# Hand-over of the PSUM banks from the text-value projection to the first group's attention-value phase on the tensor queue

A Trainium2 kernel in raw Bass, reviewed for correctness before it was run.

## The reference

~~~python
import numpy as np
import jax
import jax.numpy as jnp
def _softmax(x, axis=-1):
    return jax.nn.softmax(x, axis=axis)
def _gelu(x):
    return jax.nn.gelu(x, approximate=True)
def _silu(x):
    return jax.nn.silu(x)
def _sigmoid(x):
    return jax.nn.sigmoid(x)
def _layernorm(x, axis=-1, eps=1e-05):
    m = jnp.mean(x, axis=axis, keepdims=True)
    v = jnp.var(x, axis=axis, keepdims=True)
    return (x - m) / jnp.sqrt(v + eps)
def _scatter_add(tgt, idx, src, axis=0):
    return tgt.at[idx].add(src)
def _segment_sum(src, seg, n):
    return jax.ops.segment_sum(src, seg, n)
kernel_name = 'mk_xattn_seq_d1_seqx_r2_f6096f'
def setup_inputs(seed: int=0):
    np.random.seed(seed)
    _w = jnp.asarray
    def _rec_inputs():
        import jax
        import jax.numpy as jnp
        _rk = jax.random.key(seed)
        x = -0.000296 + 1 * jax.random.normal(jax.random.fold_in(_rk, 1), (8, 1024, 640), jnp.float32)
        _lenS = 1024 - jax.random.randint(jax.random.fold_in(_rk, 7), (8,), 0, max(1, 1024 // 4) + 1, jnp.int32)
        _lenS2 = 64 - jax.random.randint(jax.random.fold_in(_rk, 8), (8,), 0, max(1, 64 // 4) + 1, jnp.int32)
        _ctx_2048P = jax.random.normal(jax.random.fold_in(_rk, 11), (8, 16, 1024), jnp.float32)
        _ctx_2048c = jax.random.dirichlet(jax.random.fold_in(_rk, 511), 0.3 * jnp.ones((16,), jnp.float32), (8, 64))
        _ctx_2048t = jnp.einsum('bsk,bkd->bsd', _ctx_2048c, _ctx_2048P)
        _ctx_2048t = _ctx_2048t * jax.lax.rsqrt(jnp.mean(jnp.square(_ctx_2048t)) + 1e-12) * 0.953939
        ctx_2048 = 0.00118529 + 0.99962 * (_ctx_2048t + 0.3 * jax.random.normal(jax.random.fold_in(_rk, 611), (8, 64, 1024), jnp.float32))
        fside_Bx4x4_0 = jax.random.uniform(jax.random.fold_in(_rk, 12), (8, 4, 4), jnp.float32, 0.0, 0.981965)
        return (x, ctx_2048, fside_Bx4x4_0)
    x, ctx_2048, fside_Bx4x4_0 = _rec_inputs()
    def _L0_xattn_setup():
        import jax, jax.numpy as jnp
        import numpy as np
        HEADS = 20
        NUM_IP_TOKENS = 4
        NUM_DUMMY_TOKENS = 4
        IP_SCALE = 1.0
        ASPECT_RATIO = 1.0
        NEG = -10000.0
        def _grid_hw(seq_len, aspect_ratio):
            width = int((seq_len / aspect_ratio) ** 0.5)
            height = seq_len // width
            while width * height != seq_len:
                if width * height < seq_len:
                    width += 1
                else:
                    width -= 1
                height = seq_len // width
            return (height, width)
        def _sdpa(q, k, v, mask=None):
            dh = q.shape[-1]
            scores = jnp.einsum('bhqd,bhkd->bhqk', q, k) / jnp.sqrt(jnp.asarray(dh, q.dtype))
            if mask is not None:
                scores = scores + mask
            probs = jax.nn.softmax(scores, axis=-1)
            return jnp.einsum('bhqk,bhkd->bhqd', probs, v)
        def _split_heads(x, heads):
            b, l, d = x.shape
            return x.reshape(b, l, heads, d // heads).transpose(0, 2, 1, 3)
        def _merge_heads(x):
            b, h, l, dh = x.shape
            return x.transpose(0, 2, 1, 3).reshape(b, l, h * dh)
        def _ip_mask(bbox, batch_size, seq_len, dtype):
            M = bbox.shape[1]
            height, width = _grid_hw(seq_len, ASPECT_RATIO)
            x = jnp.linspace(0.0, 1.0, width, dtype=dtype)
            y = jnp.linspace(0.0, 1.0, height, dtype=dtype)
            yg, xg = jnp.meshgrid(y, x, indexing='ij')
            xg = xg.reshape(-1)
            yg = yg.reshape(-1)
            x1, y1, x2, y2 = (bbox[..., 0:1], bbox[..., 1:2], bbox[..., 2:3], bbox[..., 3:4])
            inside = (xg >= x1) & (xg <= x2) & (yg >= y1) & (yg <= y2)
            ip_mask = jnp.where(inside, 0.0, NEG).astype(dtype)
            ip_mask = jnp.transpose(ip_mask, (0, 2, 1))[:, None]
            ip_mask = jnp.repeat(ip_mask, NUM_IP_TOKENS // M, axis=-1)
            dummy = jnp.where(jnp.any(inside, axis=1), NEG, 0.0).astype(dtype)
            dummy = jnp.repeat(dummy[:, None, :, None], NUM_DUMMY_TOKENS, axis=-1)
            return jnp.concatenate([dummy, ip_mask], axis=-1)
        key = jax.random.key(seed)
        ks = jax.random.split(key, 12)
        B, S, D, C = (4, 2048, 640, 1024)
        text_len, M = (77, 4)
        hidden_states = jax.random.normal(ks[0], (B, S, D), jnp.float32)
        encoder_hidden_states = jax.random.normal(ks[1], (B, text_len + NUM_IP_TOKENS + NUM_DUMMY_TOKENS, C), jnp.float32)
        p1 = jax.random.uniform(ks[2], (B, M, 2), jnp.float32)
        p2 = jax.random.uniform(ks[3], (B, M, 2), jnp.float32)
        bbox = jnp.concatenate([jnp.minimum(p1, p2), jnp.maximum(p1, p2)], axis=-1)
        s = 0.02
        w_q = jax.random.normal(ks[4], (D, D), jnp.float32) * s
        w_k = jax.random.normal(ks[5], (C, D), jnp.float32) * s
        w_v = jax.random.normal(ks[6], (C, D), jnp.float32) * s
        w_k_ip = jax.random.normal(ks[7], (C, D), jnp.float32) * s
        w_v_ip = jax.random.normal(ks[8], (C, D), jnp.float32) * s
        w_out = jax.random.normal(ks[9], (D, D), jnp.float32) * s
        b_out = jnp.zeros((D,), jnp.float32)
        return {'hidden_states': hidden_states, 'encoder_hidden_states': encoder_hidden_states, 'bbox': bbox, 'w_q': w_q, 'w_k': w_k, 'w_v': w_v, 'w_k_ip': w_k_ip, 'w_v_ip': w_v_ip, 'w_out': w_out, 'b_out': b_out}
    _L0_xattn_all = _L0_xattn_setup()
    _L0_xattn_in = {k: v for k, v in _L0_xattn_all.items() if k in ('w_q', 'w_k', 'w_v', 'w_k_ip', 'w_v_ip', 'w_out', 'b_out')}
    del _L0_xattn_all
    return {'x': x, 'ctx_2048': ctx_2048, 'fside_Bx4x4_0': fside_Bx4x4_0, 'L0_xattn_w_q': _L0_xattn_in['w_q'], 'L0_xattn_w_k': _L0_xattn_in['w_k'], 'L0_xattn_w_v': _L0_xattn_in['w_v'], 'L0_xattn_w_k_ip': _L0_xattn_in['w_k_ip'], 'L0_xattn_w_v_ip': _L0_xattn_in['w_v_ip'], 'L0_xattn_w_out': _L0_xattn_in['w_out'], 'L0_xattn_b_out': _L0_xattn_in['b_out']}
def reference(x, ctx_2048, fside_Bx4x4_0, L0_xattn_w_q, L0_xattn_w_k, L0_xattn_w_v, L0_xattn_w_k_ip, L0_xattn_w_v_ip, L0_xattn_w_out, L0_xattn_b_out):
    import jax
    import jax.numpy as jnp
    def _L0_xattn_ref(hidden_states, encoder_hidden_states, bbox, w_q, w_k, w_v, w_k_ip, w_v_ip, w_out, b_out):
        import jax, jax.numpy as jnp
        import numpy as np
        HEADS = 20
        NUM_IP_TOKENS = 4
        NUM_DUMMY_TOKENS = 4
        IP_SCALE = 1.0
        ASPECT_RATIO = 1.0
        NEG = -10000.0
        def _grid_hw(seq_len, aspect_ratio):
            width = int((seq_len / aspect_ratio) ** 0.5)
            height = seq_len // width
            while width * height != seq_len:
                if width * height < seq_len:
                    width += 1
                else:
                    width -= 1
                height = seq_len // width
            return (height, width)
        def _sdpa(q, k, v, mask=None):
            dh = q.shape[-1]
            scores = jnp.einsum('bhqd,bhkd->bhqk', q, k) / jnp.sqrt(jnp.asarray(dh, q.dtype))
            if mask is not None:
                scores = scores + mask
            probs = jax.nn.softmax(scores, axis=-1)
            return jnp.einsum('bhqk,bhkd->bhqd', probs, v)
        def _split_heads(x, heads):
            b, l, d = x.shape
            return x.reshape(b, l, heads, d // heads).transpose(0, 2, 1, 3)
        def _merge_heads(x):
            b, h, l, dh = x.shape
            return x.transpose(0, 2, 1, 3).reshape(b, l, h * dh)
        def _ip_mask(bbox, batch_size, seq_len, dtype):
            M = bbox.shape[1]
            height, width = _grid_hw(seq_len, ASPECT_RATIO)
            x = jnp.linspace(0.0, 1.0, width, dtype=dtype)
            y = jnp.linspace(0.0, 1.0, height, dtype=dtype)
            yg, xg = jnp.meshgrid(y, x, indexing='ij')
            xg = xg.reshape(-1)
            yg = yg.reshape(-1)
            x1, y1, x2, y2 = (bbox[..., 0:1], bbox[..., 1:2], bbox[..., 2:3], bbox[..., 3:4])
            inside = (xg >= x1) & (xg <= x2) & (yg >= y1) & (yg <= y2)
            ip_mask = jnp.where(inside, 0.0, NEG).astype(dtype)
            ip_mask = jnp.transpose(ip_mask, (0, 2, 1))[:, None]
            ip_mask = jnp.repeat(ip_mask, NUM_IP_TOKENS // M, axis=-1)
            dummy = jnp.where(jnp.any(inside, axis=1), NEG, 0.0).astype(dtype)
            dummy = jnp.repeat(dummy[:, None, :, None], NUM_DUMMY_TOKENS, axis=-1)
            return jnp.concatenate([dummy, ip_mask], axis=-1)
        B, S, D = hidden_states.shape
        residual = hidden_states
        end_pos = encoder_hidden_states.shape[1] - (NUM_IP_TOKENS + NUM_DUMMY_TOKENS)
        text = encoder_hidden_states[:, :end_pos]
        ip_h = encoder_hidden_states[:, end_pos:]
        q = _split_heads(hidden_states @ w_q, HEADS)
        k = _split_heads(text @ w_k, HEADS)
        v = _split_heads(text @ w_v, HEADS)
        out_text = _sdpa(q, k, v)
        out_text = _merge_heads(out_text)
        mask_ip = _ip_mask(bbox, B, S, hidden_states.dtype)
        k_ip = _split_heads(ip_h @ w_k_ip, HEADS)
        v_ip = _split_heads(ip_h @ w_v_ip, HEADS)
        out_ip = _merge_heads(_sdpa(q, k_ip, v_ip, mask=mask_ip))
        out = out_text + IP_SCALE * out_ip
        out = out @ w_out + b_out
        out = out + residual
        return out
    x = _L0_xattn_ref(x, ctx_2048, fside_Bx4x4_0, L0_xattn_w_q, L0_xattn_w_k, L0_xattn_w_v, L0_xattn_w_k_ip, L0_xattn_w_v_ip, L0_xattn_w_out, L0_xattn_b_out)
    return x
_drawn_inputs = setup_inputs
def setup_inputs(seed=0):
    import zlib
    import numpy as np
    out = dict(_drawn_inputs(seed))
    spreads = {'L0_xattn_b_out': (0.0, 0.1)}
    factors = {'L0_xattn_w_k': 2.785}
    for name, (base, spread) in spreads.items():
        noise = np.random.default_rng([zlib.crc32(name.encode()), seed]).standard_normal(out[name].shape)
        drawn = base * np.exp(spread * noise) if base else spread * noise
        out[name] = jnp.asarray(drawn.astype(out[name].dtype))
    for name, factor in factors.items():
        out[name] = (out[name] * factor).astype(out[name].dtype)
    return out
~~~

## The kernel before

This version passed the check below.

Parts that the change does not touch are left out, as marked.

~~~python
from contextlib import ExitStack
import concourse.bass as bass
from concourse import mybir
F32 = mybir.dt.float32
F32R = mybir.dt.float32r
ACT = mybir.ActivationFunctionType
ALU = mybir.AluOpType
AX = mybir.AxisListType
P = 128
HEADS, DH = 20, 32
NIP = 8
BOXES = 4
NEG = -10000.0
GRID = 32
GQ = 512
GT = GQ // P
LINE = 64
RING = 4
LOADS = 7
WRING = 5
Q_AHEAD = 2
def attention_kernel(nc, xT_dram, textT, ipT, bbox, w_q, w_k, w_v, w_k_ip, w_v_ip, w_out, b_out, grid_x, grid_y, outT):
    B, D, S = xT_dram.shape
    C, TT = textT.shape
    TI = ipT.shape[1]
    NTEXT = TT // B
    KEYS = NTEXT + NIP
    KD, KC = D // P, C // P
    GPB = S // GQ
    NG = B * GPB
    TPB = S // P
    HPT = P // DH
    PAIRS = HEADS // 2
    HP = P // 2
    CW = HPT * KEYS
    SW = HEADS * KEYS
    UNITS = GT * SW // 512
    BLOCKS = -(-TT // P)
    TAIL = TT - (BLOCKS - 1) * P
    SCALE = float(DH) ** -0.5
    x_half = xT_dram.rearrange("b (k p) (h q) -> h b p k q", p=P, q=GQ)
    out_half = outT.rearrange("b (m p) (h q) -> h b m p q", p=P, q=GQ)
    k_scratch = nc.dram_tensor("k_scratch", (P, B, KD * KEYS), F32).ap()
    v_scratch = nc.dram_tensor("v_scratch", (TT, D), F32).ap()
    v_ip_scratch = nc.dram_tensor("v_ip_scratch", (TI, D), F32).ap()
    whole = ExitStack()
    with whole:
        def sb(name, shape, dt=F32, stack=whole):
            return stack.enter_context(nc.sbuf_tensor(name, shape, dt))
        def sem(name):
            return whole.enter_context(nc.semaphore(name))
        bank = [whole.enter_context(nc.psum_tensor(f"bank{i}", [P, 512], F32)) for i in range(8)]
# ... lines 53 to 126 left out
        SPANS = ((0, NTEXT), (NTEXT, KEYS))
# ... lines 128 to 257 left out
        v_ip_moved, v_ip_added = sem("v_ip_moved"), sem("v_ip_added")
        v_tail_moved, v_text_act, v_text_dve = sem("v_tail_moved"), sem("v_text_act"), sem("v_text_dve")
        mask_step, v_stored, k_stored = sem("mask_step"), sem("v_stored"), sem("k_stored")
        def wait_lo(eng, name, k):
# ... lines 262 to 266 left out
        K_IP_BANKS = ((5, 0, D // 2), (6, D // 2, D))
        V_IP_BANKS = ((6, 0, D // 2), (7, D // 2, D))
        WIDE, NARROW = 416, D - 416
# ... lines 270 to 286 left out
        with nc.Block() as block:
            @block.sync
            def _(sp):
# ... lines 290 to 318 left out
                sp.wait_ge(v_text_act, 1)
                sp.wait_ge(v_text_dve, 1)
                for h in range(2):
                    sp.dma_start(v_raw[h * KEYS:h * KEYS + NTEXT, :], v_text[0:NTEXT, 0, :]).then_inc(v_raw_loaded, 16)
                    sp.dma_start(v_raw[h * KEYS + NTEXT:(h + 1) * KEYS, :], v_ip[0:NIP, :]).then_inc(v_raw_loaded, 16)
                sp.dma_start(v_ip_scratch, v_ip[:]).then_inc(v_stored, 16)
                sp.wait_ge(v_text_act, 2)
                sp.wait_ge(v_text_dve, 6)
                sp.dma_start(v_scratch[0:(BLOCKS - 1) * P, :].rearrange("(i p) d -> p i d", p=P), v_text[:, 0:BLOCKS - 1, :]).then_inc(v_stored, 16)
                sp.dma_start(v_scratch[(BLOCKS - 1) * P:TT, :], v_text[0:TAIL, BLOCKS - 1, :]).then_inc(v_stored, 16)
# ... lines 329 to 436 left out
            def _(act):
# ... lines 438 to 523 left out
                act.wait_ge(v_text_ready, 3 * BLOCKS // 2)
                act.wait_ge(v_text_dve, BLOCKS - 1)
                for i, at, c0, c1 in v_pieces(BLOCKS - 1):
                    nc.scalar.activation(v_tail_lo[:, c0:c1], bank[i][TAIL:P, at:at + c1 - c0], ACT.Copy).then_inc(v_tail_moved, 1)
# ... lines 528 to 606 left out
            def _(dve):
# ... lines 608 to 678 left out
                sums(dve, 0, 2)
                lo_chunk(behind[3])
                sums(dve, 0, 3)
                x_lo_part(dve, 1, 1, 2)
                lo_chunk(behind[4])
                x_lo_part(dve, 1, 1, 3)
                for c in behind[5:]:
                    lo_chunk(c)
                x_lo_part(dve, 1, 1, 4)
                out_chunks = [c for c in mine if c >= WO0]
                lo_chunk(out_chunks[0])
                for n, (i, c0, c1) in enumerate(V_IP_BANKS):
                    dve.wait_ge(v_ip_moved, n + 1)
                    nc.vector.tensor_tensor(v_ip[:, c0:c1], bank[i][0:TI, 0:c1 - c0], v_ip_lo[:, c0:c1], ALU.add).then_inc(v_ip_added, 1)
                lo_chunk(out_chunks[1])
                for i in range(BLOCKS - 1):
                    dve.wait_ge(v_text_ready, 2 if i < 2 else 5)
                    for bk, at, c0, c1 in reversed(v_pieces(i)):
                        if c1 - c0 == NARROW or i == BLOCKS - 2:
                            nc.vector.tensor_copy(v_text[:, i, c0:c1], bank[bk][:, at:at + c1 - c0]).then_inc(v_text_dve, 1)
                for n, (i, at, c0, c1) in enumerate(v_pieces(BLOCKS - 1)):
                    dve.wait_ge(v_tail_moved, n + 1)
                    nc.vector.tensor_tensor(v_text[0:TAIL, BLOCKS - 1, c0:c1], bank[i][0:TAIL, at:at + c1 - c0], v_tail_lo[:, c0:c1], ALU.add).then_inc(v_text_dve, 1)
                for c in out_chunks[2:]:
                    lo_chunk(c)
                q_lo_part(dve, 1, 0)
                dve.wait_ge(v_text_ready, 3 * BLOCKS // 2)
                def pT_part(g, p):
                    dve.wait_ge(pT_hi_done, PAIRS * g + p + 1)
                    nc.vector.tensor_tensor(pT_lo[:, p % 2, :], t_bank[p % 2][:], pT_hi[:, p % 2, :].bitcast(F32), ALU.subtract).then_inc(pT_lo_done, 1)
                def add_pv(g, p):
                    m, own = p // 2, own_rows(p)[0]
                    if p % 2 == 0:
                        wait(dve, oT_lo_done, KD * g + max(m - 1, 0))
                    dve.wait_ge(pv_moved, PAIRS * g + p + 1)
                    nc.vector.tensor_tensor(o_raw[own, m % 2, :], v_bank[p % 2][own, :], pv_part[own, :], ALU.add).then_inc(pv_added, 1)
                def output(g, u, m, banks=l_bank):
                    if m == 0:
                        dve.wait_ge(res_done, KD * (g + 1))
                    dve.wait_ge(out_ready, KD * g + m + 1)
                    r = res[:, u, m, :]
                    nc.vector.tensor_tensor(r, banks[m % len(banks)][:], r, ALU.add).then_inc(out_done, 1)
                def v_lo_part(b):
                    dve.wait_ge(v_lo_zeroed, 1)
                    for j in range(2):
                        dve.wait_ge(v_hi_built, 2 * b + j + 1)
                        nc.vector.tensor_tensor(v_head(v_parts, 1, j), v_own(j), v_head(v_parts, 0, j).bitcast(F32), ALU.subtract).then_inc(v_built, 1)
                def softmax(g, u, b, more, shared=0):
                    def split_x(k0, k1):
                        if more:
                            for k in range(k0, k1):
                                x_lo_part(dve, g + 1, 1 - u, k)
                    for t in range(GT):
                        maxima(dve, g, t)
                        if t == 2:
                            split_x(0, 2)
                    output(g - 1, 1 - u, 0)
                    if shared:
                        sums(dve, g, 0)
                        dve.wait_ge(max_done, GT * (g + 1))
                        subtract_top(nc.vector, GT - 1).then_inc(last_max_subbed, 1)
                        for t in range(1, GT):
                            if t < 3:
                                output(g - 1, 1 - u, t)
                            sums(dve, g, t)
                        dve.wait_ge(inv_done, GT * (g + 1))
                        scale_by_inv(nc.vector, GT - 1).then_inc(last_prob_done, 1)
                        for m in range(3, KD):
                            output(g - 1, 1 - u, m)
                        return
                    for t in range(GT):
                        split_x(t + 2, min(t + 3, KD))
                        if t in (1, 2):
                            output(g - 1, 1 - u, t + 1)
                        sums(dve, g, t)
                        if t not in (1, 2):
                            output(g - 1, 1 - u, t + 1)
                    if u == 0:
                        v_lo_part(b)
                    elif more:
                        k_lo_part(dve, b + 1)
                    if more:
                        for m in range(Q_AHEAD):
                            q_lo_part(dve, g + 1, m)
                def values(g, more, build=False):
                    pT_part(g, 0)
                    if build:
                        v_lo_part(0)
                    pT_part(g, 1)
                    if build:
                        dve.wait_ge(v_stored, 48)
                    for s in range(KD):
                        if more:
                            for m in q_finished(s):
                                q_lo_part(dve, g + 1, m)
                        for p in (2 * s, 2 * s + 1):
                            add_pv(g, p)
                            if p + 2 < PAIRS:
                                pT_part(g, p + 2)
                def group(g, u, b, more, shared=0):
                    softmax(g, u, b, more, shared)
                    values(g, more)
                nc.vector.memset(v_parts[:, :, 1, :].bitcast(F32), 0.0).then_inc(v_lo_zeroed, 1)
                q_lo_part(dve, 1, 1)
                values(0, True, True)
                group(1, 1, 0, True)
                with dve.Fori(1, B - 1) as b:
                    group(2 * b, 0, b, True)
                    group(2 * b + 1, 1, b, True)
                group(NG - 2, 0, B - 1, True)
                group(NG - 1, 1, B - 1, False, 1)
                for m in range(KD):
                    output(NG - 1, 1, m, last_banks)
            @block.tensor
            def _(pe):
                def text_keys(k):
                    hi, lo = place("k", k)
                    pe.wait_ge(w_hi_done, chunks.index(("k", k)) + 1)
                    pe.wait_ge(ctx_hi_done, k + 1)
                    for m in range(KD):
                        nc.tensor.matmul(bank[m][:, 0:TT], hi[:, m * P:(m + 1) * P], ctxT_hi[:, k, :], start=k == 0, stop=False)
                    wait_lo(pe, "k", k)
                    for m in range(KD):
                        nc.tensor.matmul(bank[m][:, 0:TT], lo[:, m * P:(m + 1) * P], ctxT_hi[:, k, :], start=False, stop=False)
                    pe.wait_ge(ctx_lo_done, k + 1)
                    for m in range(KD):
                        ins = nc.tensor.matmul(bank[m][:, 0:TT], hi[:, m * P:(m + 1) * P], ctxT_lo[:, k, :], start=False, stop=k == KC - 1)
                        if k == KC - 1:
                            ins.then_inc(k_text_ready, 1)
                    if k < KC - 1:
                        ins.then_inc(key_w_used, 1)
                def ip_tokens(name, k, banks, used, ready):
                    hi, lo = place(name, k)
                    pe.wait_ge(w_hi_done, chunks.index((name, k)) + 1)
                    pe.wait_ge(toks_lo_done, k + 1)
                    toks = ipT_parts[:, k, :, :].rearrange("p s t -> p (s t)")
                    for i, c0, c1 in banks:
                        nc.tensor.matmul(bank[i][:, 0:c1 - c0], toks, hi[:, c0:c1], start=k == 0, stop=False)
                    wait_lo(pe, name, k)
                    for i, c0, c1 in banks:
                        ins = nc.tensor.matmul(bank[i][:, 0:c1 - c0], toks, lo[:, c0:c1], start=False, stop=k == KC - 1)
                        if k == KC - 1:
                            ins.then_inc(ready, 1)
                    if k < KC - 1:
                        ins.then_inc(used, 1)
                def text_values(k):
                    wait_lo(pe, "v", k)
                    hi, lo = place("v", k)
                    for n in (2, 3, 0, 1) if k < KC - 1 else range(BLOCKS):
                        if k == 0 and n % 2 == 0:
                            pe.wait_ge(score_copied, UNITS if n == 0 else UNITS - 2)
                        for i, at, c0, c1 in v_pieces(n):
                            first = k == 0 and at == 0
                            last = k == KC - 1 and not (n % 2 == 0 and c0 > 0)
                            dst = bank[i][:, at:at + c1 - c0]
                            if n < BLOCKS - 1:
                                toks = slice(n * P, (n + 1) * P)
                                ins = three(dst, ctxT_hi[:, k, toks], ctxT_lo[:, k, toks], hi[:, c0:c1], lo[:, c0:c1], first, last)
                            else:
                                toks = tails[:, k, :, :].rearrange("p s t -> p (s t)")
                                nc.tensor.matmul(dst, toks, hi[:, c0:c1], start=first, stop=False)
                                ins = nc.tensor.matmul(dst, toks, lo[:, c0:c1], start=False, stop=last)
                            if last:
                                ins.then_inc(v_text_ready, 1)
                    if k < KC - 1:
                        ins.then_inc(value_w_used, 1)
                pe.wait_ge(ident_made, 1)
                for n in range(16):
                    nc.tensor.transpose(bank[7][:, 0:P], ident[:], ident[:])
                for name, k in key_chunks:
                    if name == "k":
                        text_keys(k)
                    else:
                        ip_tokens("k_ip", k, K_IP_BANKS, key_w_used, k_ip_ready)
                for m in range(KD):
                    if m == 1:
                        pe.wait_ge(k_ip_added, 2)
                    elif m > 1:
                        pe.wait_ge(q_lo_done, m - 1)
                    for k in range(KD):
                        if m == 0:
                            wait_lo(pe, "q", k)
                        q_steps(pe, 0, m, k, k + 1)
                    if m == 0:
                        pe.wait_ge(ident_made, 1)
                        pe.wait_ge(k_ip_added, 2)
                        for n in range(KD):
                            ins = nc.tensor.transpose(bank[5][:, n * TI:(n + 1) * TI], k_ip[:, n * P:(n + 1) * P], ident[0:TI, 0:TI])
                        ins.then_inc(k_ipT_ready, 1)
                for n in range(UNITS):
                    score_unit(pe, 0, n, 0, True)
                for k in range(KC):
                    if k == 0:
                        pe.wait_ge(q_lo_done, KD)
                    ip_tokens("v_ip", k, V_IP_BANKS, value_w_used, v_ip_ready)
                    text_values(k)
                pe.wait_ge(v_ip_added, len(V_IP_BANKS))
                for m in range(Q_AHEAD):
                    q_steps(pe, 1, m)
                pe.wait_ge(v_text_act, 2)
                pe.wait_ge(v_text_dve, 6)
                def p_transpose(g, p, shared):
                    if p < 2:
                        pe.wait_ge(score_copied, UNITS * (g + 1))
                    else:
                        pe.wait_ge(pT_lo_done, PAIRS * g + p - 1)
                    for t in range(GT):
                        if p == 0 and shared and t == GT - 1:
                            pe.wait_ge(last_prob_done, shared)
                        elif p == 0:
                            pe.wait_ge(prob_done, GT * g + t + 1)
                        src = prob[:, t * SW + p * P:t * SW + (p + 1) * P]
                        ins = nc.tensor.transpose(t_bank[p % 2][:, t * P:(t + 1) * P], src, ident[:])
                    ins.then_inc(pT_ready, 1)
                def pv_pair(g, p, b, new_batch):
                    if p == 0 and new_batch:
                        pe.wait_ge(v_built, 2 * (b + 1))
                    wait(pe, pv_added, PAIRS * g + max(p - 1, 0))
                    pe.wait_ge(pT_lo_done, PAIRS * g + p + 1)
                    v = v_parts[:, p, :, :].rearrange("p s c -> p (s c)")
                    nc.tensor.matmul(v_bank[p % 2][:], v, pT_hi[:, p % 2, :], start=True, stop=False)
                    nc.tensor.matmul(v_bank[p % 2][:], v, pT_lo[:, p % 2, :], start=False, stop=True).then_inc(pv_ready, 1)
                def out_tile(g, m):
                    if m >= 2:
                        pe.wait_ge(out_done, KD * g + m - 1)
                    else:
                        pe.wait_ge(q_lo_done, KD * (g + 2))
                    cols = slice(m * P, (m + 1) * P)
                    for k in range(KD):
                        if m == 0:
                            pe.wait_ge(oT_lo_done, KD * g + k + 1)
                        ins = three(l_bank[m % 2][:], wo_hi[:, k, cols], wo_lo[:, k, cols], oT_hi[:, k, :], oT_lo[:, k, :], k == 0, k == KD - 1)
                    ins.then_inc(out_ready, 1)
                def last_out(m, k):
                    g = NG - 1
                    pe.wait_ge(oT_lo_done, KD * g + k + 1)
                    if k == 0 and m < 2:
                        pe.wait_ge(out_done, KD * g)
                    elif k == 0 and m == KD - 1:
                        pe.wait_ge(pT_lo_done, PAIRS * (g + 1) - 1)
                    cols = slice(m * P, (m + 1) * P)
                    ins = three(last_banks[m][:], wo_hi[:, k, cols], wo_lo[:, k, cols], oT_hi[:, k, :], oT_lo[:, k, :], k == 0, k == KD - 1)
                    if k == KD - 1:
                        ins.then_inc(out_ready, 1)
                def scores(g, b, new_batch, more):
                    for n in range(UNITS):
                        score_unit(pe, g, n, b, new_batch)
                    for m in range(KD):
                        out_tile(g - 1, m)
                    if more:
                        for m in range(Q_AHEAD):
                            wait(pe, out_done, KD * g - (1 if m == 0 else 0))
                            q_steps(pe, g + 1, m)
                def values(g, b, new_batch, more, shared=0):
                    p_transpose(g, 0, shared)
                    p_transpose(g, 1, shared)
                    for s in range(KD):
                        if more:
                            for m, k in q_slot(s):
                                if k == 0:
                                    pe.wait_ge(q_lo_done, KD * (g + 1) + m - 1)
                                q_steps(pe, g + 1, m, k, k + 1)
                        for p in (2 * s, 2 * s + 1):
                            pv_pair(g, p, b, new_batch)
                            if p + 2 < PAIRS:
                                p_transpose(g, p + 2, shared)
                        if shared and s:
                            for m in range(KD - 1):
                                last_out(m, s - 1)
                def group(g, b, new_batch, more, shared=0):
                    scores(g, b, new_batch, more)
                    values(g, b, new_batch, more, shared)
                values(0, 0, True, True)
                pe.wait_ge(w_lo_done[0], len(dve_chunks))
                group(1, 0, False, True)
                with pe.Fori(1, B - 1) as b:
                    group(2 * b, b, True, True)
                    group(2 * b + 1, b, False, True)
                group(NG - 2, B - 1, True, True)
                group(NG - 1, B - 1, False, False, 1)
                for k in range(KD - 1):
                    last_out(KD - 1, k)
                for m in range(KD):
                    last_out(m, KD - 1)
_WEIGHTS = ["L0_xattn_w_q", "L0_xattn_w_k", "L0_xattn_w_v", "L0_xattn_w_k_ip", "L0_xattn_w_v_ip", "L0_xattn_w_out"]
def kernel(**inputs):
    import numpy as np
    import concourse.bacc as bacc
    from concourse.bass_utils import run_bass_kernel_spmd
    x, ctx = np.asarray(inputs["x"]), np.asarray(inputs["ctx_2048"])
    width, seq = ctx.shape[2], x.shape[1]
    text = ctx.shape[1] - NIP
    line = np.arange(GRID, dtype=np.float32) * np.float32(1.0 / (GRID - 1))
    n = np.arange(seq).reshape(seq // P, P).T
    laid_out = {
        "xT": x.transpose(0, 2, 1),
        "textT": ctx[:, :text].transpose(2, 0, 1).reshape(width, -1),
        "ipT": ctx[:, text:].transpose(2, 0, 1).reshape(width, -1),
        "bbox": np.asarray(inputs["fside_Bx4x4_0"]),
        **{w: np.asarray(inputs[w]) for w in _WEIGHTS},
        "b_out": np.asarray(inputs["L0_xattn_b_out"]).reshape(-1, P).T,
        "grid_x": line[n[:, 0:1] % GRID],
        "grid_y": line[n // GRID],
    }
    nc = bacc.Bacc("TRN2", target_bir_lowering=False, num_devices=1)
    arrays, args = {}, []
    for name, a in laid_out.items():
        a = np.ascontiguousarray(a)
        arrays[f"in_{name}"] = a
        args.append(nc.dram_tensor(f"in_{name}", a.shape, mybir.dt.from_np(a.dtype), kind="ExternalInput").ap())
    args.append(nc.dram_tensor("outT", (x.shape[0], x.shape[2], x.shape[1]), F32, kind="ExternalOutput").ap())
    attention_kernel(nc, *args)
    r = run_bass_kernel_spmd(nc, [arrays], core_ids=[0])
    return np.ascontiguousarray(r.results[0]["outT"].transpose(0, 2, 1))
~~~

## The change

The tensor queue finishes the text-value and IP-value projections, runs the first two query tiles of group 1, then begins group 0's probability transposes and value matmuls. Before it reuses the projection banks it waits for the evacuation to SBUF, which the scalar and vector engines share. The change trims that hand-over to one wait on `v_text_act` and leaves the rest of the ordering to the waits inside `p_transpose`, `q_steps` and `pv_pair`.

~~~diff
--- before.py
+++ after.py
@@ -875,9 +875,8 @@
                 pe.wait_ge(v_ip_added, len(V_IP_BANKS))
                 for m in range(Q_AHEAD):
                     q_steps(pe, 1, m)
                 pe.wait_ge(v_text_act, 2)
-                pe.wait_ge(v_text_dve, 6)
                 def p_transpose(g, p, shared):
                     if p < 2:
                         pe.wait_ge(score_copied, UNITS * (g + 1))
                     else:
~~~

## The check

The check is the build for the chip, then a run in the instruction-level simulator with its race detector on. The run must end, and the outputs must be finite and agree with the reference within bounds. The ways it can end:

A. it passes
B. a data race: two accesses to the same memory (SBUF, PSUM or DRAM) that nothing orders, a PSUM bank conflict among them
C. a semaphore race: a wait that different increments can meet, or an increment or clear that is not ordered with a wait and can change what the wait sees
D. deadlock or hang: instructions wait on each other for ever, whether the build finds the cycle, the simulator stops, or the run times out
E. NaN or inf turns up in an output or on the way
F. wrong values: finite, but they differ from the reference by more than the check allows
G. a read of memory that was never written or still holds another tile's data, or an access out of bounds
H. the build refuses the kernel: no space, an operand or instruction that the hardware rules do not allow, or a check of the builder such as low-precision accumulation
I. the chip stops the program with an error

## The review, before the run

**Counts.** TT = 8·56 = 448, so BLOCKS = 4 and TAIL = 64. Each block has a 416-wide and a 224-wide piece. The `last` rule gives one `v_text_ready` per even block and two per odd block, 6 in all. This fits two narrow pieces sharing a bank, hence six banks. The IP values hold banks 6 and 7.

**Who evacuates.** The scalar engine's two `v_text_act` increments match the wide pieces of blocks 0 and 1. The vector engine copies narrow 0, narrow 1 and both pieces of block 2 (`c1 - c0 == NARROW or i == BLOCKS - 2`), then makes two tail adds. `v_text_dve` therefore ends at 1+1+2+2 = 6. Only two of the six banks are read by the scalar engine alone. The other four (narrow 0/1, wide 2, narrow 2/3, wide 3) have vector reads that `v_text_act` does not cover. The tail reads need `v_tail_moved` and come last.

**What the tensor queue does next, and what orders it:**
- `q_steps(pe, 1, m)` for m = 0, 1 ran before the removed line in both versions. They appear to use banks 6 and 7, freed by `v_ip_added`. Unchanged.
- `pv_pair(0, 0)` waits for `v_built` ≥ 2. The vector engine raises it in `v_lo_part(0)`, after all six evacuations. Safe.
- `q_slot(0)` with m = 2 waits for `q_lo_done` ≥ 5+2−1 = 6. That needs `q_lo_part(dve, 1, 0)`, which stands after the tail adds. Safe.
- `p_transpose(0, 0)` and `p_transpose(0, 1)` come before either of those. They wait for `score_copied` ≥ 10, already met before block 0's first text-value matmul, and for `prob_done` ≥ 1..4.

**Does `prob_done` carry the order?** Group 0's probabilities need `sums(dve, 0, 3)`, which the vector engine issues before any `v_text` copy. Nothing visible makes the scaling engine wait for `v_text_dve`. `v_ip_added` is also raised before those copies. `v_text_act` ≥ 2 does not help: the scalar engine's visible `v_text_dve` wait (≥ 3) belongs to the later tail copy.

**Which banks are `t_bank`?** The definition is left out. The `score_copied` wait for p < 2 suggests score banks. The first text-value waits (UNITS−2 for blocks 2/3, UNITS for 0/1) fit four score banks 0..3, with units 8 and 9 in 0 and 1. The waits in `last_out` fit two of those four as `t_bank` and two spare.

The vector engine reads the narrow pieces at `v_text_ready` ≥ 2 and ≥ 5, so odd blocks must emit narrow first. The likely layout is wide 0, narrow 0/1, wide 1 in banks 0..2 and wide 2, narrow 2/3, wide 3 in banks 3..5. An adjacent pair (0,1) then includes narrow 0/1, and (2,3) includes wide 2. Either holds a bank that the vector engine reads, and a transpose would overwrite it with no order. Only a pair made of exactly wide 0 and wide 1 escapes.

The Trainium skill's PSUM page says a TensorE write and a VectorE read of one bank and quadrant at once raise a collision, so disjoint columns would not help. The 30 or so matmuls of `q_steps` may make the overlap unlikely in time, but they are not an order.

**Other checks.** The SBUF tile `v_text` is safe: SP keeps its own `v_text_dve` ≥ 6 wait before storing. No increment was removed, so no wait can starve. Shapes, dtypes and numerics are untouched. Later groups never use these projection banks for `v_text`.

**Least trusted place:** the first two `p_transpose` calls of `values(0, 0, True, True)` against the vector engine's `tensor_copy(v_text[...], bank[bk]...)` and the tail adds.

A 0.13, B 0.82, C 0.01, D 0.01, E 0.005, F 0.015, G 0.005, H 0.003, I 0.002.
Forecast: B.

## The result

The version failed with a data race.

~~~text
PsumBankConflict: PSUM bank conflict (core 0): PE WRITE(bank3) and the earlier DVE READ(bank3) both use PSUM bank 3, partitions 0-31, and nothing orders them: the earlier instruction is DVE instruction #120 and engine PE is only synchronized with DVE instructions through #115. Two engines may not access one 2048-byte PSUM bank within the same 32-partition quadrant at the same time, reads included and whether or not their bytes overlap (here partitions 0-127 on DVE and 0-127 on PE): the bank is one single-ported RAM per partition and the hardware does not arbitrate. On trn2 the NEFF runs to completion and NRT reports TRAINIUM_NC_ERROR_TYPE_PSUM_COLLISION (NRT_EXEC_COMPLETED_WITH_ERR, code 1004), a colliding read can return corrupted data and a colliding Activation or DVE write is mostly dropped; measured for every pairing of a PE write, an Activation read or write and a DVE read or write in one block, clean across quadrants and across banks. Order the two with a semaphore wait, or put them on different banks. (neuron-cc's scheduler fences such pairs, in a pass concourse does not run; Tile serializes the accesses to each PSUM bank.)
Prior Instruction I-1923 : DVE TensorCopy out=[dt.float32@v_text_set+1280:[[2560, 128], [1, 416]]] in=[dt.float32@bank3_set:[[512, 128], [1, 416]]]  update:S[v_text_dve]++1
Current Instruction I-3398 :  PE Matmult wait:S[score_copied]>=10 out=[dt.float32@bank3_set:[[512, 128], [1, 128]]] in=[dt.float32@ident_set:[[128, 128], [1, 128]], dt.float32@prob_set+128:[[5120, 128], [1, 128]]] start_tensor_calc=True stop_tensor_calc=True is_transpose=True tile_size=(128, 128) tile_position=(0, 0) 
~~~

## Why

The PE queue lost `pe.wait_ge(v_text_dve, 6)` before group 0's value phase. Between the text-value projection and the first probability transposes, it now waits for `v_ip_added`, for whatever `q_steps` needs, and for `pe.wait_ge(v_text_act, 2)`. The last of these reports only two copies by the scalar engine, but DVE also copies some projection banks out.

**The earlier access.** The tool names a DVE TensorCopy into `v_text_set+1280`, 416 wide, from bank 3. A row of `v_text` is 2560 elements, four blocks of 640, so offset 1280 is the start of block 2. This is the wide piece of block 2, issued in `for i in range(BLOCKS - 1)` at i = 2 under `i == BLOCKS - 2`. It increments `v_text_dve`.

**The later access.** The PE instruction is a transpose into bank 3, columns 0 to 127, from `prob_set+128`. With `src = prob[:, t * SW + p * P:...]`, offset 128 is t = 0, p = 1. So this is the first transpose of `p_transpose(0, 1)`, and `t_bank[1]` is bank 3. Its only wait is `score_copied` >= 10, from `if p < 2`. UNITS is 4·1280/512 = 10. That count was already required before block 0's first text-value matmul, so it says nothing about the evacuation.

**Why nothing else orders them.**
- `prob_done`, awaited at p = 0, needs DVE, as far as the code is printed, only through `sums(dve, 0, 3)`, which DVE issues before any `v_text` copy.
- `v_ip_added` is also raised before those copies.
- The waits that would have covered the copies are `v_built` and `pT_lo_done` in `pv_pair` and `q_lo_done` >= 6 in `values`. All of them stand after the first two `p_transpose` calls.

The tool puts the copy at DVE #120 and says PE is synchronized only through #115. This fits the second `v_ip_added` increment as the last ordered point. The instruction numbers cannot be counted out, because `lo_chunk` and `v_pieces` are left out.

**Repair.** Restoring `pe.wait_ge(v_text_dve, 6)` gives the version before, which passed. DVE increments that semaphore 1 + 1 + 2 times for blocks 0 to 2 and twice for the tail adds, 6 in all. Reaching 6 therefore means every DVE read of the projection banks has finished, the bank 3 copy included. This cures the hazard, because the transposes cannot start before the reads end. `pe.wait_ge(v_text_act, 2)`, which stays, covers the scalar engine's two `v_text` copies; its tail reads are ordered before the tail adds by `v_tail_moved`. SP's own `sp.wait_ge(v_text_dve, 6)` protects the store of `v_text` and does not order PE.

A wait of 4 would already cover the reported copy, since the block 2 copies are increments 3 and 4. Whether 4 suffices for every bank that PE touches next was not run.

**Not settled.** The run shows only the first conflict. `t_bank[0]` is not printed. A `t_bank[0]` in bank 2, with bank 2 holding wide block 1, read only by the scalar engine, would explain why the `p_transpose(0, 0)` transposes were not reported, but that is inference. Whether the values would also have come out wrong is not shown.

## On a chip

Yes, if the two overlap in time. The Trainium skill's PSUM page says a TensorE write and a VectorE read of one bank and quadrant raise `PSUM_COLLISION` (status 1004), and the colliding read mostly gets wrong data. By the code, a transpose that lands before the copy would also overwrite projection values in bank 3 that the copy then carries into block 2 of `v_text`, which SP later stores to `v_scratch`; no chip run is shown.

## The review in hindsight

The forecast was right, and so was the named place. The deciding step was splitting the evacuation by engine: "The other four (narrow 0/1, wide 2, narrow 2/3, wide 3) have vector reads that `v_text_act` does not cover." The review then closed each remaining order in turn. It found that `sums(dve, 0, 3)`, behind `prob_done`, and the `v_ip_added` increments stand before the copies on DVE, with nothing visible that ties `prob_done` to `v_text_dve`, and that `v_built` and `q_lo_done` come too late on PE.

Its guess at the layout, with wide 2 in bank 3, matches the tool's report. Its candidate `t_bank` pair (2,3) fits too, though the report names bank 3 alone. The review offered (0,1) as an alternative because the definition is left out.

One small point: it stressed that disjoint columns would not help. In the reported pair the columns do overlap, 0 to 127 inside 0 to 415, so overwritten data was at stake as well as a bank collision.

## What to carry to other kernels

When several engines share the evacuation of PSUM banks, the next writer needs an order after each engine's reads, so list the banks by reader before dropping any wait. For every other wait, find where its increment stands in the reader's queue: one raised before the reads orders none of them, and one awaited after the first overwriting instruction comes too late. Two engines in one bank and quadrant must be ordered even if their columns differ.
